# A change to a kernel

A Trainium2 kernel in raw Bass. Each change is traced through the code before it is run; then its result is given, and at the end why.

## The inputs

From the reference program:

~~~python
kernel_name = 'mk_gps_d1_gnn_r16_e0ccb0'
~~~

The reference program's inputs, by name, type and shape:

~~~text
x: float32 [3125, 768]
src: int32 [50000]
dst: int32 [50000]
L0_gnn_W1: float32 [768, 768]
L0_gnn_b1: float32 [768]
L0_gnn_W2: float32 [768, 768]
L0_gnn_b2: float32 [768]
L0_mix_W_qkv: float32 [768, 2304]
L0_mix_W_proj: float32 [768, 768]
L0_mix_b_proj: float32 [768]
L0_mix_gamma: float32 [768]
L0_mix_beta: float32 [768]
L0_mix_random_features: float32 [256, 64]
L0_ffn_router_w: float32 [8, 768]
L0_ffn_w1: float32 [8, 768, 128]
L0_ffn_w2: float32 [8, 128, 768]
~~~

## The kernel

This version passes the check below. Parts that the changes do not touch are left out, as marked.

~~~python
from contextlib import ExitStack
import numpy as np
import concourse.bass as bass
from concourse import mybir
F32 = mybir.dt.float32
F16 = mybir.dt.float16
I32 = mybir.dt.int32
ALU = mybir.AluOpType
ACT = mybir.ActivationFunctionType
AXX = mybir.AxisListType.X
P = 128
N = 3125
D = 768
T = -(-N // P)
NP = T * P
K = D // P
HD = D // 2
H, DH, M = 12, 64, 256
PAIRS = H // 2
TC = 5
C = T // TC
CW = TC * P
HW = CW // 2
VW = DH + 2
UNITS = C * PAIRS
E = 50000
EPU = 14
ET = UNITS * EPU
# ... lines 29 to 36 left out
def over_tiles(eng, body, last=T):
    body(0, 0, 0)
    body(1, 1, 0)
    body(2, 0, 1)
    with eng.Fori(0, (last - 3) // 2) as i:
        body(2 * i + 3, 1, i + 1)
        body(2 * i + 4, 0, i + 2)
def reused(i):
    return not isinstance(i, int) or i > 0
class Chain:
    def __init__(self, eng, sem, base=0):
        self.eng, self.sem, self.n, self.base = eng, sem, 0, base
    def link(self, ins):
        self.n += 1
        ins.then_inc(self.sem, 1)
        self.eng.wait_ge(self.sem, self.base + self.n)
def build(nc, x, src_row, dst_row, src_col, dst_col, w_qkv, w_proj, b_proj, gamma, beta, rf_t,
          g1_t, b1, g2_t, b2, ffn_in, ffn_out, out):
    ctx = ExitStack()
    with ctx:
        sem = lambda name: ctx.enter_context(nc.semaphore(name))
        dram = lambda name, shape, dt=F32: nc.dram_tensor(name, shape, dt, kind="Internal").ap()
        cells = dram("cells", [CELLS, 1])
        cells_t = cells.rearrange("(t p f) o -> t p (f o)", t=T, p=P)
# ... lines 61 to 64 left out
        hhi_dram = dram("hhi_dram", [NP, D], F16)
        hlo_dram = dram("hlo_dram", [NP, D], F16)
# ... lines 67 to 80 left out
        RX, RT, RW, WST, RS = 0, 19200, 38400, 47616, 50688
# ... lines 82 to 93 left out
        dst_lo16, dst_hi16 = small(ET, dt=F16), small(ET, dt=F16)
# ... lines 95 to 98 left out
        dinv = small(T)
# ... lines 100 to 112 left out
        kcol, idx_all, val_all = at(RX, ET), at(RX + 420, ET, dt=I32), at(RX + 840, ET)
        idx_b, val_b = at(RX + 1260, EPU, dt=I32), at(RX + 1274, EPU)
        eint = [at(RX + 1300 + ET * i, ET, dt=I32) for i in range(8)]
        krow = at(RX + 4660, ET)
        ktmp = at(RX + 5080, ET)
        zeros = at(RX + 5500, NP)
# ... lines 119 to 123 left out
        kk = [at(RX + 1300 + 2 * CW * u, 2, CW) for u in range(2)]
# ... lines 125 to 131 left out
        qp_sb = [at(RX + 3860 + 4 * CW * u, 4, CW) for u in range(2)]
# ... lines 133 to 140 left out
        X = [at(RX + 9600 * part, T, D, dt=F16) for part in range(2)]
        a_in = [at(RT + NP * u, NP) for u in range(2)]
        a_hi = [at(RT + 6400 + 1600 * u, T, P, dt=F16) for u in range(2)]
        a_lo = [at(RT + 9600 + 1600 * u, T, P, dt=F16) for u in range(2)]
        ghi = [at(RT + 12800 + HD * u, D, dt=F16) for u in range(2)]
        glo = [at(RT + 13568 + HD * u, D, dt=F16) for u in range(2)]
        gT = [[at(RT + 14336 + HD * (2 * part + u), D, dt=F16) for u in range(2)] for part in range(2)]
        zt = [at(RT + 15872 + D * u, D) for u in range(2)]
# ... lines 149 to 152 left out
        xl = [at(RW + 6144 + D * u, D) for u in range(2)]
        yl = [at(RW + 7680 + D * u, D) for u in range(2)]
        row_a, row_g = at(WST, D), at(WST + D, D)
        row_t = at(WST + 2 * D, D)
# ... lines 157 to 174 left out
        pair = [ctx.enter_context(nc.psum_tensor(f"pair{i}", [P, 2, 512], F32)) for i in range(4)]
        bank = lambda b: pair[b // 2][:, b % 2, :]
        bank16 = lambda b: pair[b // 2][:, b % 2, :].bitcast(F16)
        wide = lambda i: pair[i][:, :, 0:HD]
        halves = lambda ap: ap.rearrange("p (a b) -> p a b", a=2)
        KV_W, QP_W, G1_W, G2_W, FIN_W, FOUT_W = range(6)
# ... lines 181 to 185 left out
        for j, w in enumerate((w_qkv[:, 0:D], w_proj)):
# ... lines 187 to 189 left out
        for seg, w in ((G1_W, g1_t), (G2_W, g2_t)):
            for k in range(K):
                items.append((seg, w[k * P:(k + 1) * P, :], D, gnn_w(k, 0), gnn_w(k, 1)))
        for k in range(K):
            items.append((FIN_W, ffn_in[k * P:(k + 1) * P, :], HB + NX, w_in(k, 0), w_in(k, 1)))
        for e in range(NX):
            items.append((FOUT_W, ffn_out[e * P:(e + 1) * P, :], D, w_out(e, 0), w_out(e, 1)))
# ... lines 197 to 201 left out
        def load_weights(sp, *segs):
            for m, (seg, src, n, _, _) in enumerate(items):
                if seg in segs:
                    if m >= 2:
                        sp.wait_ge(w_lo_done, m - 1)
                    sp.dma_start(stage[m % 2][:, 0:n], src).then_inc(w_in_sem[m % 2], 16)
        def split_hi(act, *segs):
            for m, (seg, _, n, hi, _) in enumerate(items):
                if seg in segs:
                    act.wait_ge(w_in_sem[m % 2], 16 * (m // 2 + 1))
                    nc.scalar.copy(hi, stage[m % 2][:, 0:n]).then_inc(w_hi_done, 1)
        def split_lo(dve, *segs):
            for m, (seg, _, n, hi, lo) in enumerate(items):
                if seg in segs:
                    dve.wait_ge(w_hi_done, m + 1)
                    nc.vector.tensor_tensor(lo, stage[m % 2][:, 0:n], hi, ALU.subtract).then_inc(w_lo_done, 1)
        def weights_ready(eng, seg):
            eng.wait_ge(w_lo_done, 1 + max(m for m, it in enumerate(items) if it[0] == seg))
# ... lines 220 to 222 left out
        cleared, scattered = sem("cleared"), sem("scattered")
# ... lines 224 to 228 left out
        dve_done, mvy_done = sem("dve_done"), sem("mvy_done")
        dve_links = [0]
        def links(each, times=1):
            dve_links[0] += each * times
            return dve_links[0] - each * times
# ... lines 234 to 244 left out
        def apart(eng):
            eng.sem_inc(spacer[eng], 1)
        def mm_split(dst, left, right, k, start, stop):
            for n, (a, b) in enumerate(((0, 0), (0, 1), (1, 0))):
# ... lines 249 to 255 left out
        for n, key in enumerate([("v", t) for t in range(TC)] + [("k", p) for p in range(PAIRS)]):
# ... lines 257 to 259 left out
        for n, key in enumerate([("q", p, g) for p in range(PAIRS) for g in range(4)] + [("y", t) for t in range(TC)]):
# ... lines 261 to 270 left out
        ahi_ready, alo_ready, atr_full = sem("ahi_ready"), sem("alo_ready"), sem("atr_full")
        aT_hi, aT_lo = sem("aT_hi"), sem("aT_lo")
        xl_in, xl_used = [sem("xl_in0"), sem("xl_in1")], [sem("xl_used0"), sem("xl_used1")]
        y_ready, y_st = sem("y_ready"), [sem("y_st0"), sem("y_st1")]
        rows_in = sem("rows_in")
# ... lines 276 to 282 stand in the diff
                self.a_ld = [s("a_ld0"), s("a_ld1")]
                self.ahi, self.alo, self.g_full = s("ahi"), s("alo"), s("g_full")
                self.ghi, self.glo, self.tr = s("ghi"), s("glo"), s("tr")
                self.gT_hi, self.gT_lo, self.z_full, self.z_ev = s("gT_hi"), s("gT_lo"), s("z_full"), s("z_ev")
                self.relu, self.zhi, self.zlo = s("relu"), s("zhi"), s("zlo")
# ... lines 288 to 290 left out
        L1, L2 = Layer("l1"), Layer("l2")
        f_ld, fr_ld = [sem("f_ld0"), sem("f_ld1")], [sem("fr_ld0"), sem("fr_ld1")]
        f_norm, f_hi, f_lo, f_tr, fT_hi, fT_lo = [sem(f"f_{n}") for n in ("norm", "hi", "lo", "tr", "T_hi", "T_lo")]
# ... lines 294 to 298 left out
        def _(sp):
            spacer[sp] = sem("sp_spacer")
            for i, a in enumerate((src_row, dst_row, src_col, dst_col)):
# ... lines 302 to 306 left out
            load_weights(sp, KV_W)
            sp.wait_ge(key_made, 1)
            sp.dma_start(key_dram.rearrange("u e -> (u e)").rearrange("(p f) -> p f", p=P), krow).then_inc(key_stored, 16)
            def load_x(n, u, i):
                sp.wait_ge(xn_ready, n + 1)
                sp.dma_start(x_in[u], x[bass.ds(P * (n + 2), P), :]).then_inc(x_ld[u], 16)
            over_tiles(sp, load_x, T - 2)
# ... lines 314 to 317 left out
            with sp.Fori(0, UNITS // 2 - 1) as i:
                for u in range(2):
                    sp.wait_ge(unit_scanned, 2 * i + u + 1)
                    sp.dma_start(kb[u], key_dram[bass.ds(2 * i + u + 2, 1), :].partition_broadcast(P))\
                        .then_inc(kb_in[u], 16)
            finish_phase(sp, 1)
            load_weights(sp, QP_W)
            weights_ready(sp, QP_W)
            sp.dma_start(brow3, b_proj.partition_broadcast(P)).then_inc(rows_in, 16)
            with sp.Fori(0, C) as c:
                for t in range(TC):
                    s, j = y_use[t]
# ... lines 330 to 342 stand in the diff
                for u in range(2):
                    sp.dma_start(a_in[u], cells_t[u]).then_inc(L.a_ld[u], 16)
            def next_counts(L, n, u):
# ... lines 346 to 358 stand in the diff
            load_weights(sp, G2_W)
            weights_ready(sp, G2_W)
            for dst, src in ((row_a, b2), (row_g, gamma), (row_t, beta)):
                sp.dma_start(dst, src.partition_broadcast(P)).then_inc(rows_in, 16)
            def load_l2(n, u, i):
                next_counts(L2, n, u)
                sp.wait_ge(L2.z_ev, n + 1)
                sp.dma_start(xl[u], x[bass.ds(P * (n + 2), P), :]).then_inc(L2.x_ld[u], 16)
                sp.dma_start(yl[u], y_dram[bass.ds(P * (n + 2), P), :]).then_inc(L2.x_ld[u], 16)
            over_tiles(sp, load_l2, T - 2)
# ... lines 369 to 372 left out
            load_weights(sp, FIN_W, FOUT_W)
            def load_f(n, u, i):
                sp.wait_ge(f_norm, n + 1)
                sp.dma_start(fx[u], x2_dram[bass.ds(P * (n + 2), P), :]).then_inc(f_ld[u], 16)
                sp.wait_ge(f_out, n + 1)
                sp.dma_start(fr[u], x2_dram[bass.ds(P * (n + 2), P), :]).then_inc(fr_ld[u], 16)
            over_tiles(sp, load_f, T - 2)
        @block.gpsimd
        def _(pool):
            spacer[pool] = sem("pool_spacer")
            made = Chain(pool, sem("pool_chain"))
            nc.gpsimd.memset(zeros, 0.0).then_inc(zeros_ready, 1)
# ... lines 385 to 406 left out
            def scatter(b):
                pool.wait_ge(idx_ready, b + 1)
                apart(pool)
                if reused(b):
                    pool.wait_ge(scattered, b * (16 * EPU))
                    apart(pool)
                nc.gpsimd.tensor_copy(idx_b, idx_all[:, bass.ds(b * EPU, EPU)]).then_inc(pool_copied, 1)
                nc.gpsimd.tensor_copy(val_b, val_all[:, bass.ds(b * EPU, EPU)]).then_inc(pool_copied, 1)
                pool.wait_ge(pool_copied, 2 * b + 2)
                apart(pool)
                for j in range(EPU):
                    if j % G == 0 and j:
                        pool.wait_ge(scattered, b * (16 * EPU) + 16 * j)
                        apart(pool)
                    nc.gpsimd.indirect_dma_start(
                        cells, bass.IndirectOffsetOnAxis(ap=idx_b[:, j:j + 1], axis=0), val_b[:, j:j + 1], None,
                        bounds_check=CELLS - 1, oob_is_err=False, compute_op=ALU.add).then_inc(scattered, 16)
            pool.wait_ge(cleared, 16 * T)
# ... lines 425 to 427 left out
            pool.wait_ge(scattered, 16 * ET)
            pool.wait_ge(flag_max, 1)
            nc.gpsimd.partition_all_reduce(flag_f[:, 1:2], flag_f[:, 0:1], P, bass.bass_isa.ReduceOp.max)\
                .then_inc(flag_max, 1)
        @block.scalar
# ... lines 433 to 440 stand in the diff
            def evict_hi(n):
                act.wait_ge(tr_done, n + 3)
                apart(act)
                nc.scalar.copy(xT[0][:, :, bass.ds(n * P, P)], halves6(bank16u_hi(n))).then_inc(ev_hi, 1)
            halves6 = lambda ap: ap[:, 0:D].rearrange("p (k n) -> p k n", k=K)
            slot_of = {}
            def bank16u_hi(n):
                return bank16(2 * slot_of["prev"])
            def ln1(n, u, i):
                act.wait_ge(var_ready, n + 1)
                nc.scalar.activation(bits[:, u, 0:1], bits[:, u, 1:2], ACT.Sqrt).then_inc(sd_ready, 1)
                if reused(n):
                    slot_of["prev"] = 1 - u
                    evict_hi(n - 1)
                act.wait_ge(xn_ready, n + 1)
# ... lines 456 to 461 stand in the diff
            act.wait_ge(xn_st[0], 16 * 13)
            act.wait_ge(xn_st[1], 16 * 12)
            finish_phase(act, 0)
            act.sem_inc(kp_exp, 2)
            act.sem_inc(slot_free[0], 2)
# ... lines 467 to 473 left out
            with act.Fori(0, C) as c:
                for t in range(TC):
                    s, j = slot_use[("v", t)]
                    act.wait_ge(slot_full[s], c * uses[s] + j + 1)
                    apart(act)
                    nc.scalar.activation(
                        vals[:, t, :, 0:DH].rearrange("p (a h) d -> p a h d", a=2),
                        wide(s).rearrange("p a (h d) -> p a h d", h=H // 2), ACT.Copy,
                        scale=valid[:, bass.ds(c * TC + t, 1)]).then_inc(slot_free[s], 2)
# ... lines 483 to 490 left out
            act.wait_ge(cleared, 16 * T)
            finish_phase(act, 1)
            split_hi(act, QP_W)
# ... lines 494 to 501 left out
            with act.Fori(0, C) as c:
# ... lines 503 to 519 left out
                for t in range(TC):
# ... lines 521 to 523 left out
                    nc.scalar.copy(aT[0][t % 2], bank16(6)[:, 0:D]).then_inc(aT_hi, 1)
                    s, j = y_use[t]
                    act.wait_ge(y_ready, c * TC + t + 1)
                    act.dma_start(y_dram[bass.ds(c * CW + t * P, P), :], y_sb[s]).then_inc(y_st[s], 16)
            act.wait_ge(y_st[0], 16 * C * y_uses[0])
            act.wait_ge(y_st[1], 16 * C * y_uses[1])
            act.wait_ge(sq_asked, 1)
            nc.scalar.activation(t25[:, 0, :], deg[:, 0:T], ACT.Sqrt).then_inc(sq_done, 1)
# ... lines 532 to 544 stand in the diff
                    nc.scalar.copy(a_hi[u].rearrange("p a b -> p (a b)"), a_in[u]).then_inc(L.ahi, 1)
                def split_g(n, u):
                    act.wait_ge(L.g_full, n + 3)
                    act.wait_ge(L.tr, n + 1)
                    nc.scalar.copy(halves(ghi[u]), wide(u)).then_inc(L.ghi, 1)
                def evict(n, u):
                    act.wait_ge(L.tr, n + 3)
                    nc.scalar.copy(gT[0][u], bank16(4)[:, 0:D]).then_inc(L.gT_hi, 1)
                def finish1(n, u, i):
                    act.wait_ge(L.z_ev, n + 1)
                    apart(act)
                    nc.scalar.activation(zr[u], zt[u], ACT.Relu, scale=dinv[:, bass.ds(n, 1)]).then_inc(L.relu, 1)
                    act.wait_ge(L.relu, n + 3)
                    if reused(i):
                        act.wait_ge(L.st[u], 32 * i)
                    nc.scalar.copy(zhi[u], zr[u]).then_inc(L.zhi, 1)
                    act.wait_ge(L.zhi, n + 1)
                    act.dma_start(hhi_dram[bass.ds(n * P, P), :], zhi[u]).then_inc(L.st[u], 16)
                    act.wait_ge(L.zlo, n + 1)
                    act.dma_start(hlo_dram[bass.ds(n * P, P), :], zlo[u]).then_inc(L.st[u], 16)
# ... lines 565 to 592 stand in the diff
                nc.scalar.copy(fhi[u], fn[u]).then_inc(f_hi, 1)
            def f_evict(n, u):
                act.wait_ge(f_tr, n + 3)
                nc.scalar.copy(fT[0][u], bank16(0)[:, 0:D]).then_inc(fT_hi, 1)
            def silu(n):
# ... lines 598 to 600 left out
                nc.scalar.copy(act_hi, hact).then_inc(f_ahi, 1)
            def m_evict(n, u):
                act.wait_ge(f_mtr, n + 1)
                nc.scalar.copy(mT[0][u], bank16(0)).then_inc(mT_hi, 1)
            def store(n, u):
# ... lines 606 to 612 stand in the diff
                silu(n)
                m_evict(n, u)
                if reused(n):
                    store(n - 1, 1 - u)
            over_tiles(act, experts, T - 2)
# ... lines 618 to 629 left out
        def _(dve):
            spacer[dve] = sem("dve_spacer")
            e = Chain(dve, dve_done, links(16))
            dve.wait_ge(edges_in, 64)
            for r, (row, key) in enumerate(((0, krow), (4, kcol))):
# ... lines 635 to 638 left out
                e.link(nc.vector.scalar_tensor_tensor(ktmp, d_hi, float(P * NP), d_lo, ALU.mult, ALU.add))
                e.link(nc.vector.scalar_tensor_tensor(ktmp, s_lo, float(NP), ktmp, ALU.mult, ALU.add))
                ins = nc.vector.scalar_tensor_tensor(key, s_hi, float(P), ktmp, ALU.mult, ALU.add)
# ... lines 642 to 644 left out
            e.link(nc.vector.tensor_scalar(dst_lo16, d_lo, 0.0, None, ALU.add))
            e.link(nc.vector.tensor_scalar(dst_hi16, d_hi, 0.0, None, ALU.add))
            dve.sem_inc(ev_lo, 2)
            split_lo(dve, KV_W)
            dve.wait_ge(consts, 1)
            def newton(chain, r, v, sd, t):
                chain.link(nc.vector.reciprocal(r, sd))
                chain.link(nc.vector.tensor_tensor(t, r, r, ALU.mult))
                chain.link(nc.vector.tensor_tensor(t, t, v, ALU.mult))
                chain.link(nc.vector.tensor_scalar(t, t, -0.5, 1.5, ALU.mult, ALU.add))
                chain.link(nc.vector.tensor_tensor(r, r, t, ALU.mult))
            halves6 = lambda ap: ap[:, 0:D].rearrange("p (k n) -> p k n", k=K)
            LN1_LINKS = 8
            ln1_base = links(LN1_LINKS, T)
            def evict_lo(n, u):
                dve.wait_ge(tr_done, n + 3)
                apart(dve)
                nc.vector.tensor_copy(xT[1][:, :, bass.ds(n * P, P)], halves6(bank16(2 * u + 1))).then_inc(ev_lo, 1)
            def ln1(n, u, i):
                ch = Chain(dve, dve_done, n * LN1_LINKS + ln1_base)
# ... lines 665 to 667 left out
                apart(dve)
                ch.link(nc.vector.bn_aggr(bits[:, u, 4:6], bst[:, u, :]))
                nc.vector.tensor_scalar(bits[:, u, 1:2], bits[:, u, 5:6], LN_EPS, None, ALU.add).then_inc(var_ready, 1)
                if reused(n):
# ... lines 672 to 675 left out
                if reused(i):
                    dve.wait_ge(xn_st[u], 16 * i)
                ch.link(nc.vector.tensor_scalar(xn[u], x_in[u], bits[:, u, 4:5], bits[:, u, 2:3],
                                                ALU.subtract, ALU.mult))
# ... lines 680 to 683 left out
            over_tiles(dve, ln1)
# ... lines 685 to 689 left out
            ch = Chain(dve, dve_done, links(2))
# ... lines 691 to 695 left out
            unit_base = links(UNIT_LINKS, UNITS)
            def copy_k(c, p):
                s, j = slot_use[("k", p)]
                dve.wait_ge(slot_full[s], c * uses[s] + j + 1)
                src = bank_pair(s)
                nc.vector.tensor_copy(kk[p % 2][0:DH, 0, :].rearrange("p (a b) -> p a b", a=2), src[0:DH])\
                    .then_inc(kk_cp, 1)
                nc.vector.tensor_copy(kk[p % 2][DH:P, 1, :].rearrange("p (a b) -> p a b", a=2), src[DH:P])\
# ... lines 704 to 706 left out
            def scan(c, p):
                m = c * PAIRS + p
                dve.wait_ge(kb_in[p % 2], 16 * (c * (PAIRS // 2) + p // 2 + 1))
                for j in range(EPU):
                    dve.wait_ge(scan_done, m * EPU + (j + 1))
                    nc.vector.scalar_tensor_tensor(
                        out=junk[j % 2], in0=kb[p % 2][:, (j // G) * G * P:(j // G + 1) * G * P],
                        scalar=kcol[:, bass.ds(m * EPU + j, 1)], in1=earlier[:, j % G, :], op0=ALU.is_equal,
                        op1=ALU.mult, accum_out=sums[:, j:j + 1]).then_inc(scan_done, 1)
                dve.wait_ge(scan_done, m * EPU + (EPU + 2))
                dve.sem_inc(unit_scanned, 1)
                cu = Chain(dve, dve_done, m * UNIT_LINKS + unit_base)
                cu.link(nc.vector.tensor_scalar(skip, sums, EARLIER, FAR, ALU.is_ge, ALU.mult))
                cu.link(nc.vector.tensor_tensor(idx_all[:, bass.ds(m * EPU, EPU)], kcol[:, bass.ds(m * EPU, EPU)],
                                                skip, ALU.add))
                cu.link(nc.vector.tensor_scalar(val_all[:, bass.ds(m * EPU, EPU)], sums, 0.0, None, ALU.add))
                dve.sem_inc(idx_ready, 1)
                iota_b = iota.rearrange("p (o n) -> p o n", o=1).to_broadcast([P, EPU, P])
                nc.vector.tensor_tensor(oh_lo, iota_b, dst_lo16[:, bass.ds(m * EPU, EPU)].rearrange(
                    "p (j o) -> p j o", o=1).to_broadcast([P, EPU, P]), ALU.is_equal).then_inc(oh_ready, 1)
                iota_h = iota[:, 0:26].rearrange("p (o n) -> p o n", o=1).to_broadcast([P, EPU, 26])
                nc.vector.tensor_tensor(oh_hi, iota_h, dst_hi16[:, bass.ds(m * EPU, EPU)].rearrange(
                    "p (j o) -> p j o", o=1).to_broadcast([P, EPU, 26]), ALU.is_equal).then_inc(oh_ready, 1)
            def add_kv(c, p):
# ... lines 731 to 733 left out
                nc.vector.tensor_tensor(dst, dst, bank(6)[:, 0:4 * VW], ALU.add).then_inc(kv_free, 1)
                dve.wait_ge(deg_full, m + 1)
                dve.wait_ge(deg_free, m + 1)
                nc.vector.tensor_tensor(deg, deg, bank(7)[:, 0:26], ALU.add).then_inc(deg_free, 1)
            with dve.Fori(0, C) as c:
                dve.wait_ge(slot_full[0], c * uses[0] + 1)
                apart(dve)
                nc.vector.tensor_tensor(
                    vals[:, :, :, DH], valid[:, bass.ds(c * TC, TC)].rearrange("p (t o) -> p t o", o=1)
                    .to_broadcast([P, TC, H]), ones60.rearrange("p (t h) -> p t h", t=TC), ALU.mult)\
# ... lines 744 to 751 left out
            split_lo(dve, QP_W)
            nc.vector.tensor_scalar(kv, kv, 1.0 / M, None, ALU.mult).then_inc(kv_scaled, 1)
            nc.vector.tensor_reduce(flag_f[:, 0:1], deg[:, 0:T], AXX, ALU.max).then_inc(flag_max, 1)
            dve.wait_ge(rows_in, 16)
            def copy_q(c, p):
                dve.wait_ge(qt_full, c * PAIRS + p + 1)
                src = bank_pair(0)
                nc.vector.tensor_copy(kk[p % 2][0:DH, 0, :].rearrange("p (a b) -> p a b", a=2), src[0:DH])\
                    .then_inc(qq_cp, 1)
                nc.vector.tensor_copy(kk[p % 2][DH:P, 1, :].rearrange("p (a b) -> p a b", a=2), src[DH:P])\
# ... lines 762 to 766 left out
            def normalise(c, p):
                m = c * PAIRS + p
                cn = Chain(dve, dve_done, c * (q_links + y_links) + (q_base + 4 * p))
                dve.wait_ge(o_full, m + 1)
                nc.vector.tensor_scalar(rden[:, 0:3, :], o_parts[0][2][:, :, :, DH], 1e-6, None, ALU.add)
                cn.link(nc.vector.tensor_scalar(rden[:, 3:5, :], o_parts[1][2][:, :, :, DH], 1e-6, None, ALU.add))
                cn.link(nc.vector.reciprocal(rden, rden))
                for a, b, o in o_parts:
                    cn.link(nc.vector.tensor_tensor(
                        attn[:, a:b, p * P:(p + 1) * P].rearrange("p t (h e) -> p t h e", h=2), o[:, :, :, 0:DH],
                        rden[:, a:b, :].rearrange("p t (h o) -> p t h o", o=1).to_broadcast([P, b - a, 2, DH]),
                        ALU.mult))
                dve.sem_inc(attn_done, 1)
            q_links, y_links = 4 * PAIRS, 3 * TC
            q_base = links(q_links + y_links, C)
            def chunk3(c):
# ... lines 783 to 790 left out
                def rows(t):
                    s, j = q_use[("y", t)]
                    ys, yj = y_use[t]
                    cr = Chain(dve, dve_done, c * (q_links + y_links) + (q_base + q_links + 3 * t))
                    dve.wait_ge(qp_full[s], c * q_uses[s] + j + 1)
                    dve.wait_ge(xl_in[ys], 16 * (c * y_uses[ys] + yj + 1))
                    if reused(c) or yj:
                        dve.wait_ge(y_st[ys], 16 * (c * y_uses[ys] + yj))
                    nc.vector.tensor_tensor(halves(y_sb[ys]), wide(1 + s), halves(xl3[ys]), ALU.add)\
                        .then_inc(xl_used[ys], 1)
                    dve.wait_ge(xl_used[ys], c * y_uses[ys] + yj + 2)
                    dve.sem_inc(qp_free[s], 1)
                    cr.link(nc.vector.tensor_tensor(y_sb[ys], y_sb[ys], brow3, ALU.add))
                    dve.sem_inc(y_ready, 1)
                    nc.vector.bn_stats(bst[:, 0, 0:6], y_sb[ys][:, 0:HD])
                    cr.link(nc.vector.bn_stats(bst[:, 0, 6:12], y_sb[ys][:, HD:D]))
                    apart(dve)
                    cr.link(nc.vector.bn_aggr(mvt[:, t, :], bst[:, 0, :]))
                low(0)
                for t in range(TC):
# ... lines 811 to 813 left out
                    nc.vector.tensor_copy(aT[1][t % 2], bank16(7)[:, 0:D]).then_inc(aT_lo, 1)
                    rows(t)
                nc.vector.tensor_scalar(mvy[:, bass.ds(c * TC, TC), :], mvt, 0.0, None, ALU.add).then_inc(mvy_done, 1)
                dve.wait_ge(mvy_done, c + 1)
            chunk3(0)
            with dve.Fori(1, C) as c:
                chunk3(c)
            cs = Chain(dve, dve_done, links(12))
            cs.link(nc.vector.tensor_scalar(mvy[:, :, 1], mvy[:, :, 1], LN_EPS, None, ALU.add))
            dve.sem_inc(sq_asked, 1)
            dve.wait_ge(sq_done, 2)
            newton(cs, dinv, deg[:, 0:T], t25[:, 0, :], t25[:, 2, :])
            newton(cs, ry, mvy[:, :, 1], t25[:, 1, :], t25[:, 2, :])
            dve.wait_ge(flag_max, 2)
# ... lines 828 to 843 stand in the diff
                                            a_hi[u].rearrange("p a b -> p (a b)"), ALU.subtract).then_inc(L.alo, 1)
                def split_g(n, u):
                    dve.wait_ge(L.ghi, n + 1)
                    nc.vector.tensor_tensor(halves(glo[u]), wide(u), halves(ghi[u]), ALU.subtract).then_inc(L.glo, 1)
                def evict(n, u):
                    dve.wait_ge(L.tr, n + 3)
                    nc.vector.tensor_copy(gT[1][u], bank16(5)[:, 0:D]).then_inc(L.gT_lo, 1)
                def finish1(n, u, i):
                    dve.wait_ge(L.z_full, n + 1)
                    dve.wait_ge(L.relu, n + 1)
                    nc.vector.scalar_tensor_tensor(halves(zt[u]), wide(3), dinv[:, bass.ds(n, 1)], halves(row_a),
                                                   ALU.mult, ALU.add).then_inc(L.z_ev, 1)
                    dve.wait_ge(L.zhi, n + 1)
                    nc.vector.tensor_tensor(zlo[u], zr[u], zhi[u], ALU.subtract).then_inc(L.zlo, 1)
                LINKS = 7
                l2_base = 0 if first else links(LINKS, T)
                def finish2(n, u, i):
                    cc = Chain(dve, dve_done, n * LINKS + l2_base)
                    dve.wait_ge(L.x_ld[u], 32 * i + 32)
                    cc.link(nc.vector.tensor_scalar(yl[u], yl[u], mvy[:, bass.ds(n, 1), 0], ry[:, bass.ds(n, 1)],
                                                    ALU.subtract, ALU.mult))
                    cc.link(nc.vector.tensor_tensor(yl[u], yl[u], row_g, ALU.mult))
                    cc.link(nc.vector.tensor_tensor(xl[u], xl[u], row_a, ALU.add))
                    cc.link(nc.vector.tensor_tensor(xl[u], xl[u], yl[u], ALU.add))
                    dve.wait_ge(L.z_full, n + 1)
                    if reused(i):
                        dve.wait_ge(L.st[u], 16 * i)
                    cc.link(nc.vector.scalar_tensor_tensor(halves(zt[u]), wide(3), dinv[:, bass.ds(n, 1)],
                                                           halves(xl[u]), ALU.mult, ALU.add))
                    dve.sem_inc(L.z_ev, 1)
                    nc.vector.bn_stats(bst[:, u, 0:6], zt[u][:, 0:HD])
                    cc.link(nc.vector.bn_stats(bst[:, u, 6:12], zt[u][:, HD:D]))
                    apart(dve)
# ... lines 877 to 900 stand in the diff
            dve.sem_inc(L2.done, 1)
# ... lines 902 to 908 stand in the diff
                nc.vector.tensor_scalar(fn[u], fx[u], mv2[:, bass.ds(n, 1), 0], r2[:, bass.ds(n, 1)],
                                        ALU.subtract, ALU.mult).then_inc(f_norm, 1)
                dve.wait_ge(f_hi, n + 1)
                nc.vector.tensor_tensor(flo[u], fn[u], fhi[u], ALU.subtract).then_inc(f_lo, 1)
            def f_evict(n, u):
                dve.wait_ge(f_tr, n + 3)
                nc.vector.tensor_copy(fT[1][u], bank16(1)[:, 0:D]).then_inc(fT_lo, 1)
            f_base = links(FL, T)
            def select(n, u):
                cf = Chain(dve, dve_done, n * FL + f_base)
# ... lines 919 to 922 left out
                apart(dve)
                cf.link(nc.vector.max(top, lg))
                apart(dve)
# ... lines 926 to 931 left out
                for b in range(2):
                    ins = nc.vector.tensor_tensor(
                        hsel_all[:, 4 * b:4 * b + 4, :], bank(2 + b).rearrange("p (e i) -> p e i", e=4),
                        m3[:, 4 * b:4 * b + 4].to_broadcast([P, 4, NI]), ALU.mult)
                cf.link(ins)
                nc.vector.tensor_reduce(hsel, hsel_all.rearrange("p e i -> p i e"), AXX, ALU.add).then_inc(f_hsel, 1)
# ... lines 938 to 940 left out
                for part, dst in ((act_hi, m_hi), (act_lo, m_lo)):
                    ins = nc.vector.tensor_tensor(
                        dst, part.rearrange("p (o i) -> p o i", o=1).to_broadcast([P, NX, NI]), k3, ALU.mult)
                    cf.link(ins)
                dve.sem_inc(f_mask, 1)
                cf.link(nc.vector.tensor_scalar(topf[:, 0:1], topf[:, 0:1], 0.0, None, ALU.add))
                assert cf.n == FL
            def m_evict(n, u):
                dve.wait_ge(f_mtr, n + 1)
                nc.vector.tensor_copy(mT[1][u], bank16(1)).then_inc(mT_lo, 1)
            def finish(n, u, i):
                dve.wait_ge(f_y, n + 1)
                dve.wait_ge(fr_ld[u], 16 * i + 16)
                if reused(i):
# ... lines 955 to 961 stand in the diff
                select(n, u)
                if reused(n):
                    finish(n - 1, 1 - u, i if u == 1 else i - 1)
                m_evict(n, u)
            over_tiles(dve, experts, T - 2)
# ... lines 967 to 976 left out
        def _(pe):
# ... lines 978 to 980 left out
            def turn(dst_hi, dst_lo, hi, lo, cols=K):
                for dst, part in ((dst_hi, hi), (dst_lo, lo)):
                    for k in range(cols):
                        ins = nc.tensor.transpose(dst[:, k * P:(k + 1) * P], part[:, k * P:(k + 1) * P], ident)
                return ins
            def tr1(n, u, i):
# ... lines 987 to 989 left out
                turn(bank16(2 * u), bank16(2 * u + 1), xhi[u], xlo[u]).then_inc(tr_done, 1)
            over_tiles(pe, tr1)
            finish_phase(pe, 0)
            def node_cols(c, t):
                return lambda k, part: xT[part][:, k, bass.ds(c * CW + t * P, P)]
            def chunk_cols(c):
                return lambda k, part, half: xT[part][:, k, bass.ds(c * CW + half * HW, HW)]
            def k_up(c, p):
                s, j = slot_use[("k", p)]
                pe.wait_ge(slot_free[s], 2 * (c * uses[s] + j) + 2)
                apart(pe)
# ... lines 1001 to 1035 left out
            weights_ready(pe, KV_W)
            with pe.Fori(0, C) as c:
                for t in range(TC):
                    s, j = slot_use[("v", t)]
                    pe.wait_ge(slot_free[s], 2 * (c * uses[s] + j) + 2)
                    apart(pe)
# ... lines 1042 to 1063 left out
            weights_ready(pe, QP_W)
            pe.wait_ge(kv_scaled, 1)
            def q_up(c, p):
                pe.wait_ge(qt_free, c * PAIRS + p + 1)
                apart(pe)
# ... lines 1069 to 1072 left out
            with pe.Fori(0, C) as c:
# ... lines 1074 to 1098 left out
                def turn_a(t):
# ... lines 1100 to 1103 left out
                    turn(bank16(6), bank16(7), ahi[t % 2], alo[t % 2]).then_inc(atr_full, 1)
# ... lines 1105 to 1113 left out
                    for k in range(K):
                        ins = mm_split(bank_halves(1 + s, HD), lambda k, a: aT[a][t % 2][:, k * P:(k + 1) * P],
                                       lambda k, b, half: p_w(k, b)[:, half * HD:(half + 1) * HD],
                                       k, k == 0, k == K - 1)
                    ins.then_inc(qp_full[s], 1)
# ... lines 1119 to 1130 stand in the diff
                                    for half in range(2):
                                        nc.tensor.matmul(pair[u][:, half, 0:HD], a_lo[u][:, s2, :],
                                                         X[0][:, s2, half * HD:(half + 1) * HD], start=False,
                                                         stop=False, skip_group_check=True)
                        for part in range(2):
                            for half in range(2):
                                ins = nc.tensor.matmul(pair[u][:, half, 0:HD], a_hi[u][:, s, :],
                                                       X[part][:, s, half * HD:(half + 1) * HD],
                                                       start=(s == 0 and part == 0),
# ... lines 1140 to 1147 stand in the diff
                        pe.wait_ge(L.z_ev, n)
                    for k in range(K):
                        ins = mm_split(bank_halves(3, HD), lambda k, a: gT[a][u][:, k * P:(k + 1) * P],
# ... lines 1151 to 1159 stand in the diff
                with pe.Fori(0, (T - 3) // 2) as i:
                    gather(2 * i + 3, 1)
# ... lines 1162 to 1177 stand in the diff
            def f_up(n, u):
                pe.wait_ge(fT_hi, n + 1)
                pe.wait_ge(fT_lo, n + 1)
                for k in range(K):
                    for m, (a, b) in enumerate(((0, 0), (0, 1), (1, 0))):
# ... lines 1183 to 1186 left out
            def f_mturn(n, u):
                pe.wait_ge(f_mask, n + 1)
                turn(bank16(0), bank16(1), m_hi.rearrange("p e i -> p (e i)"), m_lo.rearrange("p e i -> p (e i)"), NX)\
                    .then_inc(f_mtr, 1)
            def f_down(n, u, first=False):
                pe.wait_ge(mT_hi, n + 1)
                pe.wait_ge(mT_lo, n + 1)
                if not first:
                    pe.wait_ge(f_out, n)
                for e in range(NX):
                    ins = mm_split(bank_halves(3, HD), lambda e, a: mT[a][u][:, e * P:(e + 1) * P],
                                   lambda e, b, half: w_out(e, b)[:, half * HD:(half + 1) * HD],
# ... lines 1199 to 1204 stand in the diff
            f_up(1, 1)
# ... lines 1206 to 1211 stand in the diff
                f_up(n, u)
                pe.wait_ge(mT_hi, n)
                pe.wait_ge(mT_lo, n)
                f_turn(n + 1, 1 - u)
                f_down(n - 1, 1 - u)
# ... lines 1217 to 1224 left out
def kernel(**inputs):
# ... lines 1226 to 1229 left out
    x = _np.zeros((NP, D), _np.float32)
    x[:N] = a["x"]
    loops = _np.arange(NP, dtype=_np.int32)
    pad = _np.full(ET * P - E - NP, NP - 1, _np.int32)
    src = _np.concatenate([a["src"].astype(_np.int32), loops, pad])
    dst = _np.concatenate([a["dst"].astype(_np.int32), loops, pad])
    arrays = {
        "x": x,
        "src_row": src.reshape(P, ET), "dst_row": dst.reshape(P, ET),
        "src_col": src.reshape(ET, P).T, "dst_col": dst.reshape(ET, P).T,
# ... lines 1240 to 1255 left out
~~~

## The check

Each version is built for the chip and then run in the instruction-level simulator with its race detector on. The run must end, and the outputs must be finite and agree with the reference within bounds. A version can fail by a data race, a semaphore race, a deadlock, NaN or inf, wrong values, a read of memory that it has not written, or a refusal by the build. The simulator fills memory that was never written with NaN and refuses most reads of bytes that still belong to an earlier tile. The race detector takes semaphore waits and drains, with what follows from them, as order. Queue order serves between TensorE's matmuls and transposes, except in the row-tile case below; on another engine it does not order a compute instruction's write after an earlier compute instruction's read, whatever the distance. It also counts as data races, when nothing orders them, two engines on one PSUM bank and 32-partition quadrant, reads included; two matmuls from different row tiles of one tiling mode into one bank and quadrant; and two Pool instructions in which different Q7 cores both read or both write the same 16 partitions, the cores being counted from each operand's start partition. A wait on an engine's compute instruction covers its earlier compute instructions. Most reads of SBUF or PSUM bytes last written under another tensor's name are refused, padding included.

## Change 1, to the kernel above

~~~diff
--- before.py
+++ after.py
@@ -276,7 +276,7 @@
         pre_ld = [sem("pre_ld0"), sem("pre_ld1")]
         pre_hi, pre_lo, pre_sc = sem("pre_hi"), sem("pre_lo"), sem("pre_sc")
         sq_asked, sq_done, flag_max, flag_ready = sem("sq_asked"), sem("sq_done"), sem("flag_max"), sem("flag_ready")
-        X_in = sem("X_in")
+        X_in = [sem(f"X_in{c}") for c in range(C)]
         class Layer:
             def __init__(self, name):
                 s = lambda what: sem(f"{name}_{what}")
@@ -330,13 +330,16 @@
                     sp.wait_ge(xl_used[s], c * y_uses[s] + j + 1)
                     sp.dma_start(xl3[s], xn_dram[bass.ds(c * CW + t * P, P), :]).then_inc(xl_in[s], 16)
             finish_phase(sp, 2)
+            sp.wait_ge(scattered, 16 * ET)
+            for u in range(2):
+                sp.dma_start(a_in[u], cells_t[u]).then_inc(L1.a_ld[u], 16)
             for u in range(2):
                 sp.dma_start(xl[u], xn_dram[u * P:(u + 1) * P, :]).then_inc(pre_ld[u], 16)
-            load_weights(sp, G1_W)
             def load_pre(n, u, i):
                 sp.wait_ge(pre_sc, n + 1)
                 sp.dma_start(xl[u], xn_dram[bass.ds(P * (n + 2), P), :]).then_inc(pre_ld[u], 16)
             over_tiles(sp, load_pre, T - 2)
+            load_weights(sp, G1_W)
             weights_ready(sp, G1_W)
             sp.dma_start(row_a, b1.partition_broadcast(P)).then_inc(rows_in, 16)
             def load_counts(L):
@@ -346,13 +349,13 @@
                 sp.wait_ge(L.alo, n + 1)
                 sp.dma_start(a_in[u], cells_t[bass.ds(n + 2, 1)].rearrange("t p f -> (t p) f"))\
                     .then_inc(L.a_ld[u], 16)
-            sp.wait_ge(scattered, 16 * ET)
-            load_counts(L1)
             over_tiles(sp, lambda n, u, i: next_counts(L1, n, u), T - 2)
             finish_phase(sp, 3)
             load_counts(L2)
-            for i, src in enumerate((hhi_dram, hlo_dram)):
-                sp.dma_start(X[i], src.rearrange("(t p) d -> p t d", p=P)).then_inc(X_in, 16)
+            for c in range(C):
+                for i, src in enumerate((hhi_dram, hlo_dram)):
+                    sp.dma_start(X[i][:, c * TC:(c + 1) * TC, :],
+                                 src[c * CW:(c + 1) * CW, :].rearrange("(t p) d -> p t d", p=P)).then_inc(X_in[c], 16)
             for u in range(2):
                 sp.dma_start(xl[u], x[u * P:(u + 1) * P, :]).then_inc(L2.x_ld[u], 16)
                 sp.dma_start(yl[u], y_dram[u * P:(u + 1) * P, :]).then_inc(L2.x_ld[u], 16)
@@ -433,8 +436,6 @@
         def _(act):
             spacer[act] = sem("act_spacer")
             act.wait_ge(zeros_ready, 1)
-            for t in range(T):
-                act.dma_start(cells_t[t], zeros).then_inc(cleared, 16)
             act.wait_ge(consts, 1)
             act.sem_inc(ev_hi, 2)
             split_hi(act, KV_W)
@@ -456,6 +457,7 @@
                 act.wait_ge(tr_done, n + 1)
                 nc.scalar.copy(xhi[u], xn[u]).then_inc(hi_ready, 1)
                 act.dma_start(xn_dram[bass.ds(n * P, P), :], xn[u]).then_inc(xn_st[u], 16)
+                act.dma_start(cells_t[bass.ds(n, 1)].rearrange("t p f -> (t p) f"), zeros).then_inc(cleared, 16)
             over_tiles(act, ln1)
             slot_of["prev"] = 0
             evict_hi(T - 1)
@@ -532,13 +534,12 @@
             nc.scalar.activation(t25[:, 1, :], mvy[:, :, 1], ACT.Sqrt).then_inc(sq_done, 1)
             act.wait_ge(sq_done, 2)
             finish_phase(act, 2)
-            split_hi(act, G1_W)
             def pre(n, u, i):
                 act.wait_ge(pre_sc, n + 1)
                 apart(act)
                 nc.scalar.copy(X[0][:, bass.ds(n, 1), :].rearrange("p a b -> p (a b)"), zt[u]).then_inc(pre_hi, 1)
             over_tiles(act, pre)
-            def layer(L, first):
+            def layer(L, first, seg):
                 def counts(n, u, i):
                     act.wait_ge(L.a_ld[u], 16 * i + 16)
                     act.wait_ge(L.g_full, n + 1)
@@ -565,28 +566,31 @@
                 def finish2(n, u, i):
                     act.wait_ge(L.z_ev, n + 1)
                     act.dma_start(x2_dram[bass.ds(n * P, P), :], zt[u]).then_inc(L.st[u], 16)
-                def body(n, u, i):
-                    counts(n, u, i)
+                def body(n, u, i, more=True):
+                    if more:
+                        counts(n + 1, 1 - u, i if u == 0 else i + 1)
                     if reused(n):
                         evict(n - 1, 1 - u)
                     split_g(n, u)
                     if reused(n):
                         (finish1 if first else finish2)(n - 1, 1 - u, i if u == 1 else i - 1)
                 act.sem_inc(L.relu, 2)
-                over_tiles(act, body)
+                counts(0, 0, 0)
+                split_hi(act, seg)
+                over_tiles(act, body, T - 2)
+                body(T - 2, 1, T // 2 - 1)
+                body(T - 1, 0, T // 2, False)
                 evict(T - 1, 0)
                 (finish1 if first else finish2)(T - 1, 0, (T - 1) // 2)
                 act.wait_ge(L.st[0], (32 if first else 16) * 13)
                 act.wait_ge(L.st[1], (32 if first else 16) * 12)
-            layer(L1, True)
+            layer(L1, True, G1_W)
             finish_phase(act, 3)
-            split_hi(act, G2_W)
-            layer(L2, False)
+            layer(L2, False, G2_W)
             act.wait_ge(L2.done, 1)
             nc.scalar.activation(t25[:, 0, :], mv2[:, :, 1], ACT.Sqrt).then_inc(sq_done, 1)
             act.wait_ge(sq_done, 3)
             finish_phase(act, 4)
-            split_hi(act, FIN_W, FOUT_W)
             def f_high(n, u):
                 act.wait_ge(f_norm, n + 1)
                 act.wait_ge(f_tr, n + 1)
@@ -606,7 +610,9 @@
                 act.wait_ge(f_out, n + 1)
                 act.dma_start(out[bass.ds(n * P, P), :], fo[u]).then_inc(f_st[u], 16)
             f_high(0, 0)
+            split_hi(act, FIN_W)
             f_evict(0, 0)
+            split_hi(act, FOUT_W)
             def experts(n, u, i):
                 f_high(n + 1, 1 - u)
                 f_evict(n + 1, 1 - u)
@@ -828,16 +834,22 @@
             cs.link(nc.vector.tensor_scalar(flag_i, flag_f[:, 1:2].to_broadcast([P, 2]), COUNT_EXACT, None, ALU.is_gt))
             dve.sem_inc(flag_ready, 1)
             finish_phase(dve, 2)
-            split_lo(dve, G1_W)
-            def pre(n, u, i):
-                dve.wait_ge(pre_ld[u], 16 * i + 16)
-                nc.vector.tensor_scalar(zt[u], xl[u], dinv[:, bass.ds(n, 1)], None, ALU.mult).then_inc(pre_sc, 1)
+            def pre_low(n, u):
                 dve.wait_ge(pre_hi, n + 1)
                 nc.vector.tensor_tensor(X[1][:, bass.ds(n, 1), :].rearrange("p a b -> p (a b)"), zt[u],
                                         X[0][:, bass.ds(n, 1), :].rearrange("p a b -> p (a b)"), ALU.subtract)\
                     .then_inc(pre_lo, 1)
+            def pre(n, u, i):
+                dve.wait_ge(pre_ld[u], 16 * i + 16)
+                if reused(i):
+                    dve.wait_ge(pre_lo, n - 1)
+                    apart(dve)
+                nc.vector.tensor_scalar(zt[u], xl[u], dinv[:, bass.ds(n, 1)], None, ALU.mult).then_inc(pre_sc, 1)
+                if reused(n):
+                    pre_low(n - 1, 1 - u)
             over_tiles(dve, pre)
-            def layer(L, first):
+            pre_low(T - 1, 0)
+            def layer(L, first, seg):
                 def counts(n, u):
                     dve.wait_ge(L.ahi, n + 1)
                     nc.vector.tensor_tensor(a_lo[u].rearrange("p a b -> p (a b)"), a_in[u],
@@ -877,24 +889,30 @@
                     cc.link(nc.vector.bn_aggr(mvt[:, u, :], bst[:, u, :]))
                     nc.vector.tensor_scalar(mv2[:, bass.ds(n, 1), :].rearrange("p a b -> p (a b)"), mvt[:, u, :],
                                             0.0, None, ALU.add).then_inc(L.zlo, 1)
-                def body(n, u, i):
-                    counts(n, u)
+                def body(n, u, i, more=True):
+                    if more:
+                        counts(n + 1, 1 - u)
                     if reused(n):
                         evict(n - 1, 1 - u)
                     split_g(n, u)
                     if reused(n):
                         (finish1 if first else finish2)(n - 1, 1 - u, i if u == 1 else i - 1)
-                over_tiles(dve, body)
+                counts(0, 0)
+                split_lo(dve, seg)
+                if first:
+                    dve.wait_ge(rows_in, 32)
+                else:
+                    dve.wait_ge(rows_in, 80)
+                    cb = Chain(dve, dve_done, links(1))
+                    cb.link(nc.vector.tensor_tensor(row_a, row_a, row_t, ALU.add))
+                over_tiles(dve, body, T - 2)
+                body(T - 2, 1, T // 2 - 1)
+                body(T - 1, 0, T // 2, False)
                 evict(T - 1, 0)
                 (finish1 if first else finish2)(T - 1, 0, (T - 1) // 2)
-            dve.wait_ge(rows_in, 32)
-            layer(L1, True)
+            layer(L1, True, G1_W)
             finish_phase(dve, 3)
-            split_lo(dve, G2_W)
-            dve.wait_ge(rows_in, 80)
-            cb = Chain(dve, dve_done, links(1))
-            cb.link(nc.vector.tensor_tensor(row_a, row_a, row_t, ALU.add))
-            layer(L2, False)
+            layer(L2, False, G2_W)
             dve.wait_ge(L2.zlo, T)
             cb = Chain(dve, dve_done, links(6))
             cb.link(nc.vector.tensor_scalar(mv2[:, :, 1], mv2[:, :, 1], LN_EPS, None, ALU.add))
@@ -902,7 +920,6 @@
             dve.wait_ge(sq_done, 3)
             newton(cb, r2, mv2[:, :, 1], t25[:, 0, :], t25[:, 2, :])
             finish_phase(dve, 4)
-            split_lo(dve, FIN_W, FOUT_W)
             FL = 12
             def f_low(n, u, i):
                 dve.wait_ge(f_ld[u], 16 * i + 16)
@@ -955,7 +972,9 @@
                     dve.wait_ge(f_st[u], 16 * i)
                 nc.vector.tensor_tensor(halves(fo[u]), wide(3), halves(fr[u]), ALU.add).then_inc(f_out, 1)
             f_low(0, 0, 0)
+            split_lo(dve, FIN_W)
             f_evict(0, 0)
+            split_lo(dve, FOUT_W)
             def experts(n, u, i):
                 f_low(n + 1, 1 - u, i if u == 0 else i + 1)
                 f_evict(n + 1, 1 - u)
@@ -1119,12 +1138,17 @@
             finish_phase(pe, 2)
             pe.wait_ge(flag_ready, 1)
             large = pe.value_load(flag_i[0:1, 0:1], min_val=0, max_val=1)
-            def layer(L, seg):
+            def layer(L, seg, rows):
                 pe.sem_inc(L.g_full, 2)
                 pe.sem_inc(L.tr, 2)
-                def gather(n, u):
+                def gather(n, u, rows=None):
                     pe.wait_ge(L.alo, n + 1)
                     for s in range(T):
+                        if rows is not None:
+                            rows(s)
+                        if s == T // 2 and reused(n):
+                            pe.wait_ge(L.glo, n)
+                            turn(bank16(4), bank16(5), ghi[1 - u], glo[1 - u]).then_inc(L.tr, 1)
                         if s == T - 1:
                             with pe.If(large):
                                 for s2 in range(T):
@@ -1140,8 +1164,6 @@
                                                        stop=(s == T - 1 and part == 1), skip_group_check=True)
                     ins.then_inc(L.g_full, 1)
                 def transform(n, u, first=False):
-                    pe.wait_ge(L.glo, n + 1)
-                    turn(bank16(4), bank16(5), ghi[u], glo[u]).then_inc(L.tr, 1)
                     pe.wait_ge(L.gT_hi, n + 1)
                     pe.wait_ge(L.gT_lo, n + 1)
                     if not first:
@@ -1151,9 +1173,9 @@
                                        lambda k, b, half: gnn_w(k, b)[:, half * HD:(half + 1) * HD],
                                        k, k == 0, k == K - 1)
                     ins.then_inc(L.z_full, 1)
+                gather(0, 0, rows)
+                gather(1, 1)
                 weights_ready(pe, seg)
-                gather(0, 0)
-                gather(1, 1)
                 transform(0, 0, True)
                 gather(2, 0)
                 transform(1, 1)
@@ -1162,16 +1184,14 @@
                     transform(2 * i + 2, 0)
                     gather(2 * i + 4, 0)
                     transform(2 * i + 3, 1)
+                pe.wait_ge(L.glo, T)
+                turn(bank16(4), bank16(5), ghi[0], glo[0]).then_inc(L.tr, 1)
                 transform(T - 1, 0)
-            pe.wait_ge(pre_lo, T)
-            layer(L1, G1_W)
+            layer(L1, G1_W, lambda s: pe.wait_ge(pre_lo, s + 1))
             finish_phase(pe, 3)
-            pe.wait_ge(X_in, 32)
-            layer(L2, G2_W)
+            layer(L2, G2_W, lambda s: pe.wait_ge(X_in[s // TC], 32) if s % TC == 0 else None)
             finish_phase(pe, 4)
             pe.sem_inc(f_tr, 2)
-            weights_ready(pe, FIN_W)
-            weights_ready(pe, FOUT_W)
             def f_turn(n, u):
                 pe.wait_ge(f_lo, n + 1)
                 turn(bank16(0), bank16(1), fhi[u], flo[u]).then_inc(f_tr, 1)
@@ -1199,6 +1219,7 @@
                                    e, e == 0, e == NX - 1)
                 ins.then_inc(f_y, 1)
             f_turn(0, 0)
+            weights_ready(pe, FIN_W)
             f_up(0, 0)
             f_turn(1, 1)
             f_mturn(0, 0)
@@ -1206,6 +1227,7 @@
             pe.wait_ge(mT_hi, 1)
             pe.wait_ge(mT_lo, 1)
             f_turn(2, 0)
+            weights_ready(pe, FOUT_W)
             f_down(0, 0, True)
             f_mturn(1, 1)
             def f_body(n, u):
~~~

### Trace

1. The diff, hunk by hunk.
 - `X_in` becomes five semaphores, one per chunk of `TC` = 5 tiles.
 - SP: loads of `a_in` for L1 move ahead of the `pre` loads. `load_weights(sp, G1_W)` moves behind them. The X reload becomes ten DMAs.
 - ACT: the clears of `cells` move into `ln1`, one per tile. `layer` takes `seg`, runs `counts` one tile ahead and calls `split_hi` itself. FIN and FOUT splits move behind `f_high` and `f_evict`.
 - DVE: `pre` is pipelined with `pre_low`. `layer` does `counts(0, 0)`, `split_lo`, the `rows_in` wait and, for L2, a `cb` chain that adds `row_t` to `row_a`. FIN and FOUT splits move.
 - PE: the transposes (banks 4, 5) move from `transform` into the next `gather`. `rows` waits are per tile in L1 and per chunk in L2, and `weights_ready` moves later.

2. Clears. `act.wait_ge(zeros_ready, 1)` stays in front. With T = 25, `over_tiles` runs n = 0, 1, 2 and then 3..24, so 25 DMAs bring `cleared` to 16 * 25 = 400. Pool waits for `16 * T`, the full count, and ACT waits for the same before `finish_phase(act, 1)`, which keeps `zeros` alive. The destination view `"t p f -> (t p) f"` is [128, 3200], the shape of `zeros`. This closes.

3. Early `a_in`. `a_in` spans words 19200..25599. `pre` uses X (0..19199), `zt` (from 35072) and `xl` (from 44544). There is no overlap, and the load stands behind `finish_phase(sp, 2)` and `scattered` at 16 * ET.

4. `pre` on DVE. Can `zt[u]` be overwritten while in use? At n = 2 the line `dve.wait_ge(pre_lo, n - 1)` asks for 1, which is `pre_low(0)`. That subtraction itself stood behind `pre_hi` 1, so ACT's read is done too. At n = 24 it asks for 23, which is `pre_low(22)`. The tail `pre_low(T - 1, 0)` makes 25. The write of `zt[0]` in `finish1(0)` follows `L.z_full` 1, which follows `gather(0, 0, rows)` and its waits up to `pre_lo` 25. This closes.

5. PE in a layer. Who holds `gather(2)` off pair 0 while `split_g(0)` still reads it? `transform` lost its `glo` wait, but `gather(1, 1)` at s = 12 waits `L.glo` 1 before turn 0, and PE is past that before `gather(2, 0)`. At n = 4, `gather(3)` waited `glo` 3, covering split 2. Bank 4 is rewritten by turn 1 inside `gather(2)`, after `transform(0)` waited `gT_hi` 1 and `gT_lo` 1. The last turn, of tile 24, follows `transform(23)` and waits `glo` 25. Turns write banks 4 and 5 while the open groups sit in banks 0..3, so by the Trainium skill's page on PSUM the cleared bits belong to another bank. This closes.

6. L1 on ACT and DVE. `counts(0)` needs `a_ld` 16 and `g_full` 1, and PE adds 2 at the start. Then come the G1 splits, fed by SP, which depends only on `w_lo_done`. `rows_in` 32 is the 16 of `brow3` and the 16 of `b1`. `body(0)` makes `counts(1)`, so `alo` 2 lets `gather(1)` run. `body(T - 2, 1, 11)` calls `counts(24, 0, 12)`, which asks `a_ld[0]` for 208 = 13 loads of 16; the even tiles number 13. L1 runs to its end.

7. X reload. Each `X_in[c]` receives 2 * 16 = 32, and the wait at s % 5 == 0 asks for 32. This closes.

8. L2 on DVE, the `cb` chain. `links` hands out bases in call order: it adds `each * times` and returns the old total. `Chain.link` increments `dve_done` and then waits for `base + n`. So allocation order has to equal execution order. Does it still? In the old code `cb = Chain(dve, dve_done, links(1))` stood before `layer(L2, False)`. The total there may be called B, and the chains run so far have brought `dve_done` to B. `cb` got base B, and inside `layer` the line `l2_base = 0 if first else links(LINKS, T)` got B + 1.

9. In the new code, `layer(L2, False, G2_W)` first executes `l2_base = 0 if first else links(LINKS, T)`, among the definitions above `body`. It takes base B and moves the total to B + 7 * 25 = B + 175. Only afterwards does `cb = Chain(dve, dve_done, links(1))` run, with base B + 175. Its single link increments `dve_done` to B + 1 and then issues `wait_ge(dve_done, B + 176)`.

10. Could anything supply the other 175? They are the links of `finish2`, 7 per tile over 25 tiles. These stand on the same DVE stream, after this wait, in `over_tiles(dve, body, T - 2)` and the tail. Every printed chain on `dve_done` belongs to DVE; Pool's chain uses `pool_chain`. L1 took no links, so nothing spare is left over. `base` is a Python number fixed at trace time, and no branch skips this. DVE stops for good in L2 after `counts(0, 0)` and `split_lo(dve, G2_W)`. PE then waits in `gather(1, 1)` for `L.alo` 2, and ACT in `split_g(0)` for `L.ghi`'s successors downstream.

11. Correction to step 10 on ACT: `split_g(0)` there needs only `g_full` 3 and `tr` 1 and goes through. ACT stops in `body(1)` at `evict(0)`, which needs `tr` 3, and turn 0 sits in the blocked `gather(1)`. SP stops in `load_l2` on `alo`. All engines end up waiting.

12. The expert phase. PE waits FIN before `f_up(0, 0)` and FOUT before `f_down(0, 0, True)`. The split orders on ACT and DVE match (FIN, `f_evict`, FOUT), and `f_turn(0, 0)` needs no weights. No fault shows there, and it is never reached.

13. Weighing: the moved waits on banks, `zt` and X close by named lines. The base of `cb` is taken after that of `finish2` while its link runs before, a certain stall on every schedule, with no earlier race found in phases 0 to 3. The forecast is that the run stops in the second layer with DVE waiting for `dve_done`.

Verdict before the run: it deadlocks (chance of passing: 3 in 100).

### Result

The version deadlocked.

~~~text
DeadlockException: Deadlock detected!
simulate(): machine quiescent with 41 timeline(s) still parked — deadlock:
  core 0 I-10242: parked on SemWait { wait: SyncWait { sync_type: semaphore, id: 96, ant_name: Some("barrier_Pool_Activation_PE_DVE_SP_gather"), wait_mode: sem_ge_imm, wait_value: Some(4), wait_reg: None }, receive_overhead_ns: 8 }
  core 0 I-1646: parked on SemWait { wait: SyncWait { sync_type: semaphore, id: 215, ant_name: Some("l2_tr"), wait_mode: sem_ge_imm, wait_value: Some(3), wait_reg: None }, receive_overhead_ns: 8 }
  core 0 I-358: parked on SemWait { wait: SyncWait { sync_type: semaphore, id: 219, ant_name: Some("l2_z_ev"), wait_mode: sem_ge_imm, wait_value: Some(1), wait_reg: None }, receive_overhead_ns: 0 }
  core 0 I-4154: parked on SemWait { wait: SyncWait { sync_type: semaphore, id: 125, ant_name: Some("dve_done"), wait_mode: sem_ge_imm, wait_value: Some(691), wait_reg: None }, receive_overhead_ns: 11 }
  core 0 I-8618: parked on SemWait { wait: SyncWait { sync_type: semaphore, id: 211, ant_name: Some("l2_alo"), wait_mode: sem_ge_imm, wait_value: Some(2), wait_reg: None }, receive_overhead_ns: 29 }
[cut]
~~~

## Trying a fix

Steps 8 to 10 found it. `I-4154` waits for `dve_done` 691, which is B + 176 with B = 515: `finish2` reserved 175 links first. Step 11 errs on SP: `I-358` waits for `l2_z_ev` 1, past `alo` 1. The repair must reserve the link of `cb` before `l2_base`.

~~~diff
--- before.py
+++ after.py
@@ -869,4 +869,5 @@
                     nc.vector.tensor_tensor(zlo[u], zr[u], zhi[u], ALU.subtract).then_inc(L.zlo, 1)
                 LINKS = 7
+                cb_base = 0 if first else links(1)
                 l2_base = 0 if first else links(LINKS, T)
                 def finish2(n, u, i):
@@ -904,5 +905,5 @@
                 else:
                     dve.wait_ge(rows_in, 80)
-                    cb = Chain(dve, dve_done, links(1))
+                    cb = Chain(dve, dve_done, cb_base)
                     cb.link(nc.vector.tensor_tensor(row_a, row_a, row_t, ALU.add))
                 over_tiles(dve, body, T - 2)
~~~

The link of `cb` now waits for 516, which its own increment gives, and `finish2` of tile 0 starts at base 516. After 175 links the total is 691, the base of the following `links(6)`. The first layer still takes none. The remaining risk is a fault that the stall hid, in the second layer's tail or the expert phase, where FIN and FOUT splits moved and some address lines are left out. The printed waits there agree, so passing is likely. Chance of passing: 86 in 100.

The patched version passed the check.

The patched version passed, so the second layer's tail and the expert phase, which the stall had hidden, ran through; it was not run on a chip. The patch cures the fault by reserving in execution order, adds no wait and gives up no overlap or part of the change. Moving the `l2_base` line below the `cb` link would serve too, since `finish2` reads that name only when called. No hunk is proven alone.

## Why change 1 failed

`links` hands out bases in call order, and `Chain.link` waits right after its own increment, so on one semaphore the bases have to be reserved in the order in which the chains run. The rule comes from the code. Before the change, `cb` stood ahead of `layer(L2, False)`, which kept the two orders equal. A chip would hang as well: the Trainium skill's page on hangs names unsatisfiable semaphore waits as a cause.

The trace in hindsight. The deciding steps are 9 and 10, where `cb` gets its base after `finish2`, and they hold on that point. Step 10's closing words, ACT "in `split_g(0)` for `L.ghi`'s successors", are false; step 11 corrects them to `evict(0)` on `tr` 3, as the message has it.

Step 11 is false in "SP stops in `load_l2` on `alo`". `next_counts(L2, 0, 0)` asks for `alo` 1, which `counts(0, 0)` supplies; the next line, `sp.wait_ge(L2.z_ev, n + 1)`, blocks.

The result bears out where DVE and ACT stop, and shows the wait for `l2_alo` 2 that step 10 gives to PE. Step 12's part stands in the patched version too, which passed.

To carry over. When a chain that takes its semaphore base from a running build-time counter is moved, check that bases are still allocated in the order in which the chains execute.
